# A change to a kernel

A Trainium2 kernel in raw Bass. Each change is traced through the code before it is run; then its result is given, and at the end why.

## The inputs

From the reference program:

~~~python
kernel_name = 'mk_gnn_preln_d1_gnn_r64_0878eb'
_drawn_inputs = setup_inputs
def setup_inputs(seed: int=0):
    np.random.seed(seed)
    _w = jnp.asarray
    def _rec_inputs():
        import jax
        import jax.numpy as jnp
        _gk = jax.random.key(seed)
        x = -0.000202 + 1 * jax.random.normal(jax.random.fold_in(_gk, 1), (100000, 64), jnp.float32)
        src = jax.random.randint(jax.random.fold_in(_gk, 2), (25000,), 0, 100000, jnp.int32)
        dst = jax.random.randint(jax.random.fold_in(_gk, 3), (25000,), 0, 100000, jnp.int32)
        _o = jnp.argsort(dst, stable=True)
        src = src[_o]
        dst = dst[_o]
        edge_attr_32 = 0.000189758 + 1.00013 * jax.random.normal(jax.random.fold_in(_gk, 11), (25000, 32), jnp.float32)
        return (x, src, dst, edge_attr_32)
    x, src, dst, edge_attr_32 = _rec_inputs()
    def _L0_gnn_setup():
        import jax, jax.numpy as jnp
        import numpy as np
        N_NODES = 100000
        N_EDGES = 25000
        NODE_F = 64
        EDGE_F = 32
        BN_EPS = 1e-05
        key = jax.random.key(seed)
        ks = jax.random.split(key, 8)
        in_dim = 2 * NODE_F + EDGE_F
        scale = 1.0 / np.sqrt(in_dim)
        return {'node_attrs': jax.random.normal(ks[0], (N_NODES, NODE_F), jnp.float32), 'edge_index': jax.random.randint(ks[1], (2, N_EDGES), 0, N_NODES, jnp.int64), 'edge_attrs': jax.random.normal(ks[2], (N_EDGES, EDGE_F), jnp.float32), 'W_f': jax.random.normal(ks[3], (in_dim, NODE_F), jnp.float32) * scale, 'b_f': jnp.zeros((NODE_F,), jnp.float32), 'W_s': jax.random.normal(ks[4], (in_dim, NODE_F), jnp.float32) * scale, 'b_s': jnp.zeros((NODE_F,), jnp.float32), 'gamma': jnp.ones((NODE_F,), jnp.float32), 'beta': jnp.zeros((NODE_F,), jnp.float32)}
    _L0_gnn_all = _L0_gnn_setup()
    _L0_gnn_in = {k: v for k, v in _L0_gnn_all.items() if k in ('W_f', 'b_f', 'W_s', 'b_s', 'gamma', 'beta')}
    del _L0_gnn_all
    return {'x': x, 'src': src, 'dst': dst, 'edge_attr_32': edge_attr_32, 'L0_gnn_W_f': _L0_gnn_in['W_f'], 'L0_gnn_b_f': _L0_gnn_in['b_f'], 'L0_gnn_W_s': _L0_gnn_in['W_s'], 'L0_gnn_b_s': _L0_gnn_in['b_s'], 'L0_gnn_gamma': _L0_gnn_in['gamma'], 'L0_gnn_beta': _L0_gnn_in['beta']}
def setup_inputs(seed=0):
    import zlib
    import numpy as np
    out = dict(_drawn_inputs(seed))
    spreads = {'L0_gnn_b_f': (0.0, 0.8),
     'L0_gnn_b_s': (0.0, 0.8),
     'L0_gnn_gamma': (1.0, 0.2),
     'L0_gnn_beta': (0.0, 0.1)}
    factors = {}
    for name, (base, spread) in spreads.items():
        noise = np.random.default_rng([zlib.crc32(name.encode()), seed]).standard_normal(out[name].shape)
        drawn = base * np.exp(spread * noise) if base else spread * noise
        out[name] = jnp.asarray(drawn.astype(out[name].dtype))
    for name, factor in factors.items():
        out[name] = (out[name] * factor).astype(out[name].dtype)
    return out
~~~

## The kernel

This version passes the check below. Parts that the changes do not touch are left out, as marked.

~~~python
from contextlib import ExitStack
import concourse.bass as bass
from concourse import mybir
F32 = mybir.dt.float32
BF16 = mybir.dt.bfloat16
I32 = mybir.dt.int32
ALU = mybir.AluOpType
ACT = mybir.ActivationFunctionType
AX = mybir.AxisListType
P = 128
NODES, EDGES, F, EF = 100000, 25000, 64, 32
EPS = 1e-5
TILES = 4
GATHERED = 2 * TILES
BULK = 16
ROWS = GATHERED + BULK
E_COLS = EDGES // P
E_REST = EDGES - P * E_COLS
ALL_TILES = E_COLS + 1
GROUPS = ALL_TILES // TILES
LAST = GROUPS - 1
N_ROWS = NODES // P
N_REST = NODES - P * N_ROWS
LAST_ROWS = N_ROWS - BULK * LAST
UNROLL = 6
ITERS = LAST // UNROLL
SKEW = 4
STEPS = GROUPS + SKEW
SLOTS = 3
G_SLOTS = 6
SPILL = 19
KEPT_ROWS = (GROUPS - SPILL) * BULK
ACC_FIRST = 8
CATCH_UP = (24, 32, 40)
ZERO_PARTS = 16
ZERO_EARLY = 5
DUMP = (TILES + 1) * P
assert ALL_TILES == TILES * GROUPS and ITERS * UNROLL == LAST and UNROLL % SLOTS == 0 and UNROLL % G_SLOTS == 0
assert 0 < LAST_ROWS < BULK
assert (SPILL + 1 + SKEW) % UNROLL == 0
S_BLK = 32
K_BLK = 32
BLOCKS = [(r, min(S_BLK, SPILL * BULK - r)) for r in range(0, SPILL * BULK, S_BLK)]
SPILLED_BLOCKS = len(BLOCKS)
BLOCKS += [(r, min(K_BLK, N_ROWS - r)) for r in range(SPILL * BULK, N_ROWS, K_BLK)]
NB = len(BLOCKS)
M_BUFS = 9
SQ_ROWS = 20
SQ_BUFS = 2
SQ_SPAN = 24
Y_ROWS = 32
BANK_ROWS = 8
PSUM_BANKS = 8
Y_FIRST = 4
Y_AHEAD = 2
SPLIT = 3
class Group:
    def __init__(self, it, off):
        self.it, self.off = it, off
    def back(self, n):
        return Group(self.it, self.off - n)
    @property
    def known(self):
        return isinstance(self.it, int)
    @property
    def n(self):
        return self.it * UNROLL + self.off
    def slot(self, ring):
        return self.off % ring
    def uses(self, ring):
        return self.it * (UNROLL // ring) + self.off // ring
    def exists(self):
        return not self.known or 0 <= self.n < GROUPS
    def nodes(self):
        return not self.known or SKEW <= self.n < STEPS
    @property
    def first_row(self):
        return 0 if self.exists() else GATHERED
    @property
    def end_row(self):
        return ROWS if self.nodes() else GATHERED
def wait_group(eng, sem, g, per=1):
    if not g.known or g.n >= 0:
        eng.wait_ge(sem, per * (g.n + 1) if per > 1 else g.n + 1)
def in_steps(g):
    return not g.known or 0 <= g.n < STEPS
def run_groups(eng, step, extra):
    for u in range(UNROLL):
        step(Group(0, u))
    with eng.Fori(1, ITERS) as it:
        for u in range(UNROLL):
            step(Group(it, u))
    for u in range(GROUPS - LAST + extra):
        step(Group(ITERS, u))
def build(nc, x, src, dst, ea, w_f, b_f, w_s, b_s, gamma, beta, out, msgs, y_spill):
# ... lines 96 to 99 left out
    with ExitStack() as outer:
        def sem(name):
            return outer.enter_context(nc.semaphore(name))
        def keep(name, shape, dt=F32):
            return outer.enter_context(nc.sbuf_tensor(name, shape, dt))
# ... lines 105 to 114 left out
def stage_one(nc, sem, x, src, dst, ea, w_f, b_f, w_s, b_s, msgs, y_spill,
              x_rows, ea_tiles, m_rows, y_kept, ones, ident, eps_col, one_col, msg_sum):
    with ExitStack() as ctx:
        def sb(name, shape, dt=F32):
            return ctx.enter_context(nc.sbuf_tensor(name, shape, dt))
        def ps(name, shape):
            return ctx.enter_context(nc.psum_tensor(name, shape, F32))
# ... lines 122 to 219 left out
        X_LAST, EA_LAST = 2, 3
        block = ctx.enter_context(nc.Block(no_gpsimd_drain=True))
        @block.sync
        def _(sp):
            for c, v in enumerate((src, dst)):
                sp.dma_start(ids[:, c, 0:E_COLS],
                             v[0:P * E_COLS].rearrange("(p t) -> p t", p=P)).then_inc(ids_main, 16)
            for c, v in enumerate((src, dst)):
                sp.dma_start(ids[0:E_REST, c, E_COLS:ALL_TILES],
                             v[P * E_COLS:EDGES].rearrange("(p t) -> p t", t=1)).then_inc(ids_rest, 16)
                sp.dma_start(ids[E_REST:P, c, E_COLS:ALL_TILES],
                             v[0:P - E_REST].rearrange("(p t) -> p t", t=1)).then_inc(ids_rest, 16)
            sp.wait_ge(w_cleared, 1)
            for c, (w, b) in enumerate(((w_f, b_f), (w_s, b_s))):
                cols = slice(c * F, (c + 1) * F)
                sp.dma_start(w_z[0:F, cols], w[0:F, :]).then_inc(w_loaded, 16)
# ... lines 236 to 240 left out
            def load_nodes(g):
                slot = g.slot(SLOTS)
                wait_group(sp, y_done, g.back(SLOTS))
                if g.known and g.n == STEPS - 1:
                    sp.dma_start(xn[:, slot, 0:LAST_ROWS, :],
                                 x_rows[:, BULK * LAST:N_ROWS, :]).then_inc(x_loaded[slot], 16)
                    sp.dma_start(xn[0:N_REST, slot, LAST_ROWS, :],
                                 x[P * N_ROWS:NODES, :]).then_inc(x_loaded[slot], 16)
                else:
                    sp.dma_start(xn[:, slot, :, :],
                                 x_rows[:, bass.ds((g.n - SKEW) * BULK, BULK), :]).then_inc(x_loaded[slot], 16)
            def load_edges(g):
                slot = g.slot(SLOTS)
                wait_group(sp, ea_turned, g.back(SLOTS))
                if g.known and g.n == LAST:
                    sp.dma_start(eas[:, slot, 0:TILES - 1, :],
                                 ea_tiles[:, E_COLS - TILES + 1:E_COLS, :]).then_inc(ea_loaded[slot], 16)
# ... lines 258 to 264 left out
            def load(g):
                if g.nodes():
                    load_nodes(g)
                if g.exists():
                    load_edges(g)
            whole = N_ROWS // BULK * BULK
            def zero_table(u):
                n = whole // ZERO_PARTS
                sp.dma_start(m_rows[:, u * n:(u + 1) * n, :].rearrange("p (n r) f -> p n (r f)", r=BULK),
                              zeros[:, :].unsqueeze(1).to_broadcast([P, n // BULK, BULK * F])
                              ).then_inc(table_zeroed, 16)
                if u == ZERO_PARTS - 1:
                    sp.dma_start(m_rows[:, whole:N_ROWS, :],
                                  zeros[:, 0:(N_ROWS - whole) * F].rearrange("p (r f) -> p r f", f=F)
                                  ).then_inc(table_zeroed, 16)
                    over = (N_REST + DUMP) // 96
                    sp.dma_start(msgs[P * N_ROWS:NODES + DUMP, :].rearrange("(p r) f -> p (r f)", p=96),
                                  zeros[0:96, 0:over * F]).then_inc(table_zeroed, 16)
# ... lines 283 to 286 left out
            for u in range(SLOTS, UNROLL + 1):
                end = min(ZERO_PARTS, 2 * ZERO_EARLY + 1 + 3 * (u - SLOTS))
                for k in range(done, end):
                    zero_table(k)
# ... lines 291 to 299 left out
        def _(pool):
            pool.sem_inc(slots_free, UNROLL - 1)
            pool.memset(ident[:, :], 0.0).then_inc(masks_set, 1)
            pool.memset(upto[:, :], 1.0).then_inc(masks_set, 1)
            pool.wait_ge(masks_set, 2)
            pool.affine_select(out=ident[:, :], in_=ident[:, :], compare_op=ALU.not_equal, fill=1.0,
                               base=0, pattern=[[-1, P]], channel_multiplier=1).then_inc(masks_made, 1)
            pool.affine_select(out=upto[:, :], in_=upto[:, :], compare_op=ALU.is_ge, fill=0.0,
                               base=0, pattern=[[-1, P]], channel_multiplier=1).then_inc(masks_made, 1)
            def gather(n, tiles):
                if n >= G_SLOTS:
                    pool.wait_ge(centred, n - G_SLOTS + 1)
                for j in tiles:
                    for c in range(2):
                        pool.indirect_dma_start(
                            xg[:, n % G_SLOTS, 2 * j + c, :], None, x,
                            bass.IndirectOffsetOnAxis(ap=ids[:, c, n * TILES + j:n * TILES + j + 1], axis=0),
                        ).then_inc(gathered[n % G_SLOTS], 16)
            def accumulate(n):
                pool.wait_ge(comb_copied, n + 1)
                pool.wait_ge(target_done, n + 1)
                if n:
                    pool.wait_ge(accumulated, 16 * TILES * n)
                pool.sem_inc(slots_free, 1)
                for j in range(TILES):
                    pool.indirect_dma_start(
                        msgs, bass.IndirectOffsetOnAxis(ap=target[:, n % UNROLL, j:j + 1], axis=0),
                        comb[:, n % UNROLL, j, :], None, compute_op=ALU.add,
                    ).then_inc(accumulated, 16)
            pool.wait_ge(ids_main, 32)
            behind = 0
            for n in range(GROUPS):
                if n == LAST:
                    pool.wait_ge(ids_rest, 64)
                gather(n, range(0, TILES // 2))
                if n in CATCH_UP:
                    accumulate(behind)
                    behind += 1
                gather(n, range(TILES // 2, TILES))
                if n == ACC_FIRST:
                    pool.wait_ge(table_zeroed, 16 * (ZERO_PARTS + 2))
                if n >= ACC_FIRST:
                    accumulate(behind)
                    behind += 1
            for n in range(behind, GROUPS):
                accumulate(n)
            pool.wait_ge(accumulated, 16 * ALL_TILES)
        @block.vector
        def _(dve):
# ... lines 349 to 355 left out
            dve.wait_ge(masks_made, 2)
            dve.tensor_reduce(small[:, 0:1], upto[:, :], AX.X, ALU.add).then_inc(prep, 1)
            dve.wait_ge(prep, 1)
            for j in range(TILES):
                dve.tensor_scalar(dump_row[:, j:j + 1], small[:, 0:1], float(NODES + P * j - 1), None, ALU.add)
            dve.tensor_scalar(small[:, 1:2], small[:, 0:1], float(E_REST) + 0.5, None, ALU.is_lt)
            dve.tensor_scalar(small[:, 2:3], small[:, 0:1], float(NODES + TILES * P - 1), None, ALU.add)
            dve.tensor_copy(src_f[:, :], ids[:, 0, :]).then_inc(prep, 1)
            dve.wait_ge(prep, 2)
# ... lines 365 to 368 left out
            dve.tensor_scalar(src_f[:, E_COLS:ALL_TILES], small[:, 3:4], small[:, 1:2], small[:, 2:3],
                              ALU.mult, ALU.add).then_inc(prep, 1)
            dve.wait_ge(prep, 4)
            dve.tensor_copy(ident_b[:, :], ident[:, :])
# ... lines 373 to 380 left out
            def stage_sources(g):
                wait_group(dve, target_done, g.back(UNROLL))
                dve.tensor_copy(own_b[:, g.slot(UNROLL), :, :], src_b[:, :, bass.ds(g.n * TILES, TILES)])
                dve.tensor_copy(own[:, g.slot(UNROLL), :],
                                src_f[:, bass.ds(g.n * TILES, TILES)]).then_inc(own_staged, 1)
            def less_mean(g, rows, x_of):
                n = rows.stop - rows.start
                return dve.scalar_tensor_tensor(
                    out=xc[:, g.slot(2), rows, :], in0=row_sum[:, rows].unsqueeze(2).to_broadcast([P, n, F]),
                    scalar=-1.0 / F, in1=x_of, op0=ALU.mult, op1=ALU.add)
            def centre_nodes(g):
                slot, rows = g.slot(SLOTS), slice(GATHERED, ROWS)
                extra = 16 * (X_LAST - 1) if g.known and g.n == STEPS - 1 else 0
                dve.wait_ge(x_loaded[slot], 16 * (g.uses(SLOTS) - len(range(slot, SKEW, SLOTS))) + 16 + extra)
                wait_group(dve, centred, g.back(1))
                dve.tensor_reduce(row_sum[:, rows], xn[:, slot, :, :], AX.X, ALU.add).then_inc(nodes_summed, 1)
                wait_group(dve, nodes_summed, g.back(SKEW))
                wait_group(dve, y_done, g.back(2))
                ins = less_mean(g, rows, xn[:, slot, :, :])
                if not g.exists():
                    ins.then_inc(centred, 1)
            def centre_edges(g):
                slot, rows = g.slot(G_SLOTS), slice(0, GATHERED)
                dve.wait_ge(gathered[slot], 16 * GATHERED * g.uses(G_SLOTS) + 16 * GATHERED)
                wait_group(dve, centred, g.back(1))
                dve.tensor_reduce(row_sum[:, rows], xg[:, slot, :, :], AX.X, ALU.add).then_inc(edges_summed, 1)
                wait_group(dve, edges_summed, g)
                wait_group(dve, z_turned, g.back(2))
                less_mean(g, rows, xg[:, slot, :, :]).then_inc(centred, 1)
            def sum_squares(g):
                wait_group(dve, squared, g)
                wait_group(dve, lnv_done, g.back(1))
                rows = slice(g.first_row, g.end_row)
                dve.tensor_reduce(row_ssq[:, rows], sq[:, rows, :], AX.X, ALU.add).then_inc(ssq_done, 1)
            def count_not_later(g, b):
                if b == 0:
                    wait_group(dve, src_spread, g)
                    wait_group(dve, later_done, g.back(1))
                ins = dve.scalar_tensor_tensor(
                    out=not_later[:, b, :], in0=ps_src[:, b, :], scalar=own[:, g.slot(UNROLL), b:b + 1],
                    in1=upto[:, :], op0=ALU.is_equal, op1=ALU.mult, accum_out=no_later[:, b:b + 1])
                if b == TILES - 1:
                    ins.then_inc(not_later_done, 1)
            def targets(g):
                rows = own[:, g.slot(UNROLL), :]
                wait_group(dve, same_done, g)
                wait_group(dve, not_later_done, g)
                dve.tensor_tensor(later[:, :], matches[:, :], no_later[:, :], ALU.subtract).then_inc(later_done, 1)
                wait_group(dve, moved_done, g.back(1))
                dve.tensor_tensor(gap[:, :], dump_row[:, :], rows, ALU.subtract).then_inc(gap_done, 1)
                wait_group(dve, later_done, g)
                wait_group(dve, gap_done, g)
# ... lines 433 to 436 left out
                wait_group(dve, slots_free, g)
                dve.tensor_tensor(target[:, g.slot(UNROLL), :], moved[:, :], rows, ALU.add).then_inc(target_done, 1)
            def softplus(g):
                wait_group(dve, spl_done, g)
                wait_group(dve, msg_done, g.back(1))
                wait_group(dve, gate_done, g.back(1))
                dve.scalar_tensor_tensor(out=soft[:, :, :], in0=ps_v[g.slot(2)][:, :, :], scalar=0.0, in1=spl[:, :, :],
                                         op0=ALU.max, op1=ALU.add).then_inc(soft_done, 1)
            def normalise(g):
                wait_group(dve, rstd_done, g)
                rows = slice(g.first_row, g.end_row)
                h = xc[:, g.slot(2), rows, :]
                dve.scalar_tensor_tensor(out=h, in0=h, scalar=0.0,
                                         in1=row_rstd[:, rows].unsqueeze(2)
                                         .to_broadcast([P, g.end_row - g.first_row, F]),
                                         op0=ALU.max, op1=ALU.mult).then_inc(h_done, 1)
            def residual(g, spill, part):
                if not g.nodes():
                    if part == TILES - 1:
                        dve.sem_inc(y_done, 1)
                    return
                if part == 0:
                    wait_group(dve, h_done, g)
# ... lines 460 to 462 left out
                row = (g.n - SKEW) * BULK - (0 if spill else SPILL * BULK) + part * n
                rows = slice(GATHERED + part * n, GATHERED + (part + 1) * n)
                of_x = slice(part * n, (part + 1) * n)
                ins = dve.tensor_tensor(y_kept[:, bass.ds(row, n), :], xc[:, g.slot(2), rows, :],
                                        xn[:, g.slot(SLOTS), of_x, :], ALU.add)
                if part == TILES - 1:
                    ins.then_inc(y_done, 1)
            def message(g):
                wait_group(dve, gate_done, g)
                wait_group(dve, comb_done, g.back(1))
                dve.tensor_tensor(msg[:, :, :], gate[:, :, :], soft[:, :, F:2 * F], ALU.mult).then_inc(msg_done, 1)
            def step(g, spill):
# ... lines 475 to 494 left out
                if g.back(2).exists():
                    softplus(g.back(2))
            step(Group(0, 0), True)
            dve.wait_ge(w_loaded, 16 * (4 + 2 * TILES + 2))
            dve.tensor_scalar(w_z[:, 0:F], w_z[:, 0:F], -1.0, None, ALU.mult)
# ... lines 500 to 510 left out
            for k in range(SPLIT):
                if k == 0:
                    ins = dve.tensor_scalar(b_cast[:, :], b_part[:, k, :], ident[0:SPLIT, k:k + 1], None, ALU.mult)
                else:
                    ins = dve.scalar_tensor_tensor(out=b_cast[:, :], in0=b_part[:, k, :],
                                                   scalar=ident[0:SPLIT, k:k + 1], in1=b_cast[:, :],
                                                   op0=ALU.mult, op1=ALU.add)
                ins.then_inc(prep, 1)
                dve.wait_ge(prep, 14 + k)
            for u in range(1, UNROLL):
                step(Group(0, u), True)
            first_kept = (SPILL + 1 + SKEW) // UNROLL
            with dve.Fori(1, first_kept) as it:
                for u in range(UNROLL):
                    step(Group(it, u), True)
            with dve.Fori(first_kept, ITERS) as it:
                for u in range(UNROLL):
                    step(Group(it, u), False)
            for u in range(STEPS - LAST + 1):
                step(Group(ITERS, u), False)
            dve.wait_ge(comb_done, GROUPS)
            dve.tensor_reduce(msg_sum[:, :], ps_sum[:, :, :].rearrange("p t f -> p f t"), AX.X,
                              ALU.add).then_inc(sum_kept, 1)
        @block.scalar
        def _(act):
# ... lines 536 to 544 left out
            def square(g):
                wait_group(act, centred, g)
                wait_group(act, ssq_done, g.back(1))
                rows = slice(g.first_row, g.end_row)
                act.activation(sq[:, rows, :], xc[:, g.slot(2), rows, :], ACT.Square).then_inc(squared, 1)
            def rstd(g):
                wait_group(act, ssq_done, g)
                wait_group(act, rstd_done, g.back(1))
                rows = slice(g.first_row, g.end_row)
                act.activation(row_lnv[:, rows], row_ssq[:, rows], ACT.Ln, bias=eps_col[:, 0:1],
                               scale=1.0 / F).then_inc(lnv_done, 1)
                wait_group(act, lnv_done, g)
                wait_group(act, h_done, g.back(1))
                act.activation(row_rstd[:, rows], row_lnv[:, rows], ACT.Exp, scale=-0.5).then_inc(rstd_done, 1)
            def gates(g):
                wait_group(act, soft_done, g)
                wait_group(act, msg_done, g.back(1))
                act.activation(gate[:, :, :], soft[:, :, 0:F], ACT.Exp, scale=-1.0).then_inc(gate_done, 1)
            def copy_turned(g):
                wait_group(act, ea_turned, g)
                wait_group(act, v_done, g.back(1))
                act.activation(ea_t[:, :], ps_e, ACT.Copy).then_inc(ea_copied, 1)
                wait_group(act, z_turned, g)
                act.activation(z_t[:, :, :], ps_z[:, :, :], ACT.Copy).then_inc(z_copied, 1)
            def softplus_log(g):
                wait_group(act, v_done, g)
                wait_group(act, soft_done, g.back(1))
                act.activation(spl[:, :, :], ps_v[g.slot(2)][:, :, :], ACT.Abs).then_inc(spl_steps, 1)
                act.wait_ge(spl_steps, 2 * g.n + 1)
                act.activation(spl[:, :, :], spl[:, :, :], ACT.Exp, scale=-1.0).then_inc(spl_steps, 1)
                act.wait_ge(spl_steps, 2 * g.n + 2)
                act.activation(spl[:, :, :], spl[:, :, :], ACT.Ln, bias=one_col[:, 0:1]).then_inc(spl_done, 1)
# ... lines 577 to 589 left out
            def copy_comb(g):
                wait_group(act, comb_done, g)
                wait_group(act, slots_free, g)
                act.activation(comb[:, g.slot(UNROLL), :, :], ps_c, ACT.Copy).then_inc(comb_copied, 1)
            def spill(g):
                wait_group(act, y_done, g)
                row = (g.n - SKEW) * BULK
                act.dma_start(y_spill[:, bass.ds(row, BULK), :],
                              y_kept[:, bass.ds(row, BULK), :]).then_inc(spilled, 16)
            def step(g, spills):
# ... lines 600 to 611 left out
                if g.back(2).exists():
                    same_source(g.back(2))
                if spills and g.back(1).nodes():
                    spill(g.back(1))
            for u in range(UNROLL):
                step(Group(0, u), True)
            first_kept = (SPILL + 1 + SKEW) // UNROLL
            with act.Fori(1, first_kept) as it:
                for u in range(UNROLL):
                    step(Group(it, u), True)
            with act.Fori(first_kept, ITERS) as it:
                for u in range(UNROLL):
                    step(Group(it, u), False)
            for u in range(STEPS - LAST + 1):
                step(Group(ITERS, u), False)
            act.wait_ge(spilled, 16 * SPILL)
        @block.tensor
        def _(pe):
            pe.wait_ge(masks_made, 2)
            pe.wait_ge(consts, 1)
            pe.wait_ge(prep, 16)
            pe.matmul(ps_sum[:, :, :].rearrange("p t f -> p (t f)"), zeros[:, 0:P], zeros[:, 0:TILES * F], start=True, stop=True,
                      skip_group_check=True).then_inc(sum_started, 1)
            def turn_edges(g):
                extra = 16 * (EA_LAST - 1) if g.known and g.n == LAST else 0
                pe.wait_ge(ea_loaded[g.slot(SLOTS)], 16 * g.uses(SLOTS) + 16 + extra)
                wait_group(pe, ea_copied, g.back(1))
                wait_group(pe, comb_copied, g.back(2))
                pe.transpose(ps_e, eas[:, g.slot(SLOTS), :, :].rearrange("p t f -> p (t f)"),
                             ident[:, :]).then_inc(ea_turned, 1)
            def spread_sources(g):
                wait_group(pe, same_done, g.back(1))
                wait_group(pe, not_later_done, g.back(1))
                wait_group(pe, own_staged, g)
                for j in range(TILES):
                    for c in range(2):
                        ins = pe.matmul(ps_src[:, j, :], own_b[:, g.slot(UNROLL), c, j:j + 1].to_broadcast([P, P]),
                                        ident_b[:, :], start=(c == 0), stop=(c == 1))
                ins.then_inc(src_spread, 1)
            def turn_z(g):
                wait_group(pe, h_done, g)
                wait_group(pe, z_copied, g.back(1))
                for j in range(TILES):
                    ins = pe.transpose(ps_z[:, j, :],
                                       xc[:, g.slot(2), 2 * j:2 * j + 2, :].rearrange("p c f -> p (c f)"),
                                       ident[:, :])
                ins.then_inc(z_turned, 1)
            def products(g):
                wait_group(pe, soft_done, g.back(2))
                v = ps_v[g.slot(2)]
                wait_group(pe, ea_copied, g)
                wait_group(pe, z_copied, g)
                pe.matmul(v[:, :, :], ones_r[:, :], b_cast[:, :].unsqueeze(1).to_broadcast([SPLIT, TILES, 2 * F]),
                          start=True, stop=True)
                pe.matmul(v[:, :, :], ea_t[:, :], w_e[:, :, :], start=False, stop=True, skip_group_check=True)
                for j in range(TILES):
                    ins = pe.matmul(v[:, j, :], z_t[:, j, :], w_z[:, :], start=False, stop=True,
                                    skip_group_check=True)
                ins.then_inc(v_done, 1)
            def combine(g):
# ... lines 672 to 674 left out
                for j in range(TILES):
                    for b in range(j + 1):
                        pe.matmul(ps_c[:, j, :], same[:, b, j, :], msg[:, b, :], start=(b == 0), stop=(b == j))
                last = g.known and g.n == LAST
                whole = TILES - 1 if last else TILES
                ins = pe.matmul(ps_sum[:, 0:whole, :], ones[:, :], msg[:, 0:whole, :], start=False, stop=True,
                                skip_group_check=True)
                if last:
                    ins = pe.matmul(ps_sum[:, whole, :], real[:, :], msg[:, whole, :], start=False, stop=True,
                                    skip_group_check=True)
                ins.then_inc(comb_done, 1)
            def step(g):
                if g.back(3).exists():
                    combine(g.back(3))
                if g.back(1).exists():
                    turn_z(g.back(1))
                    turn_edges(g.back(1))
                    products(g.back(1))
                    spread_sources(g.back(1))
            run_groups(pe, step, 3)
def stage_two(nc, sem, msgs, y_spill, gamma, beta, out, m_rows, out_rows, y_kept, ones, ident, eps_col, msg_sum):
    with ExitStack() as ctx:
        def sb(name, shape, dt=F32):
            return ctx.enter_context(nc.sbuf_tensor(name, shape, dt))
        m_buf = sb("m_buf", [P, M_BUFS, max(n for _, n in BLOCKS), F])
        m_rest = sb("m_rest", [N_REST, F])
        sq_acc = sb("sq_acc", [P, SQ_ROWS, F])
        sq_row = sb("sq_row", [P, F])
        gam = sb("gam", [P, F])
        bet = sb("bet", [P, F])
        mean = sb("mean", [P, F])
        mean2 = sb("mean2", [P, F])
        var = sb("var", [P, F])
        lnv = sb("lnv", [P, F])
        scale = sb("scale", [P, F])
        shift = sb("shift", [P, F])
        part = sb("part", [P, SPLIT, F], BF16)
        left = sb("left", [P, SPLIT, F])
        shift_row = sb("shift_row", [P, F], BF16)
        ones_b = sb("ones_b", [SPLIT, P], BF16)
        gram_diag = sb("gram_diag", [P, 2, F])
        ps_all = ctx.enter_context(nc.psum_tensor("ps_all", [P, 2 * Y_ROWS, F], F32))
        ps_sq = [ps_all[:, i * SQ_SPAN:i * SQ_SPAN + SQ_ROWS, :] for i in range(SQ_BUFS)]
        ps_tot = ps_all[:, SQ_BUFS * SQ_SPAN, :]
        ps_gram = ps_all[:, SQ_BUFS * SQ_SPAN + BANK_ROWS:SQ_BUFS * SQ_SPAN + BANK_ROWS + 2, :].rearrange(
            "p r f -> p (r f)")
        m_loaded = [sem(f"m_loaded{i}") for i in range(M_BUFS)]
        rest_loaded = sem("rest_loaded")
        affine_loaded = sem("affine_loaded")
        y_loaded = [sem(f"y_loaded{i}") for i in range(SPILLED_BLOCKS)]
        block_squared = sem("block_squared")
        acc_cleared = sem("acc_cleared")
        block_added = sem("block_added")
        acc_reduced = sem("acc_reduced")
        block_crossed = sem("block_crossed")
        diag_taken = sem("diag_taken")
        total_ready = sem("total_ready")
        var_ready = sem("var_ready")
        ln_ready = sem("ln_ready")
        rstd_ready = sem("rstd_ready")
        chain = sem("chain")
        shift_ready = sem("shift_ready")
        split_done = sem("split_done")
        scaled = sem("scaled")
        y_taken = sem("y_taken")
        y_summed = sem("y_summed")
        added = sem("added")
        rest_done = sem("rest_done")
        stored = [sem(f"stored{i}") for i in range(M_BUFS)]
        rest_stored = sem("rest_stored")
        def squared_rows(b):
            n = BLOCKS[b][1]
            return BANK_ROWS if b == NB - 1 else n * SQ_ROWS // S_BLK
        held = list(range(NB - M_BUFS, NB))
        order = held + list(range(SPILLED_BLOCKS, NB - M_BUFS)) + list(range(SPILLED_BLOCKS))
        assert len(order) == NB
        rest_row = (LAST - SPILL) * BULK + LAST_ROWS
        def buf_of(i):
            return order[i] % M_BUFS if i < M_BUFS else order[i % M_BUFS] % M_BUFS
        def loads_of(i):
            b = buf_of(i)
            return len([k for k in range(NB) if k % M_BUFS == b]) + len(
                [k for k in range(M_BUFS, i + 1) if buf_of(k) == b])
        def stores_of(i):
            return len([k for k, _, _ in y_parts if k <= i and buf_of(k) == buf_of(i)])
        def y_of(b):
            n = BLOCKS[b][1]
            r0 = BLOCKS[b if b >= SPILLED_BLOCKS else order[takes[b]]][0] - SPILL * BULK
            return y_kept[:, r0:r0 + n, :]
        takes = {}
        for b in sorted(range(SPILLED_BLOCKS), key=lambda b: -BLOCKS[b][1]):
            takes[b] = min(i for i in range(NB) if order[i] >= SPILLED_BLOCKS and i not in takes.values()
                           and BLOCKS[order[i]][1] >= BLOCKS[b][1])
        y_loads = sorted(takes, key=lambda b: takes[b])
        def part_rows(i):
            return {0: BANK_ROWS, 1: Y_ROWS // 2, NB - 2: BANK_ROWS, NB - 1: BANK_ROWS}.get(i, Y_ROWS)
        y_parts = [(i, r, min(part_rows(i), BLOCKS[b][1] - r)) for i, b in enumerate(order)
                   for r in range(0, BLOCKS[b][1], part_rows(i))]
        def sums_of(i):
            return len([k for k, _, _ in y_parts if k <= i])
        bank_of = []
        for _, _, n in y_parts:
            bank_of.append(sum((m + BANK_ROWS - 1) // BANK_ROWS for _, _, m in y_parts[:len(bank_of)]) % PSUM_BANKS)
            assert bank_of[-1] * BANK_ROWS + n <= PSUM_BANKS * BANK_ROWS
        def banks(k):
            return set(range(bank_of[k], bank_of[k] + (y_parts[k][2] + BANK_ROWS - 1) // BANK_ROWS))
        def ps_y(k):
            return ps_all[:, bank_of[k] * BANK_ROWS:bank_of[k] * BANK_ROWS + y_parts[k][2], :]
        def held_by(k):
            return max([j + 1 for j in range(k) if banks(j) & banks(k)], default=0)
        block = ctx.enter_context(nc.Block())
        @block.sync
        def _(sp):
            for b, (r0, n) in enumerate(BLOCKS):
                if b == M_BUFS:
                    sp.dma_start(m_rest[:, :], msgs[P * N_ROWS:NODES, :]).then_inc(rest_loaded, 16)
                    for to, row in ((gam, gamma), (bet, beta)):
                        sp.dma_start(to[:, :], row.rearrange("(a f) -> a f", a=1).to_broadcast([P, F])
                                     ).then_inc(affine_loaded, 16)
                if b >= M_BUFS:
                    sp.wait_ge(block_squared, b - M_BUFS + 1)
                    sp.wait_ge(block_crossed, b - M_BUFS + 1)
                sp.dma_start(m_buf[:, b % M_BUFS, 0:n, :], m_rows[:, r0:r0 + n, :]).then_inc(m_loaded[b % M_BUFS], 16)
            def load_y(b):
                r0, n = BLOCKS[b]
                sp.wait_ge(y_taken, sums_of(takes[b]))
                sp.dma_start(y_of(b), y_spill[:, r0:r0 + n, :]).then_inc(y_loaded[b], 16)
            for b in y_loads[:Y_AHEAD]:
                load_y(b)
            for i in range(M_BUFS, NB):
                r0, n = BLOCKS[order[i]]
                sp.wait_ge(stored[buf_of(i)], 16 * stores_of(i - M_BUFS))
                sp.dma_start(m_buf[:, buf_of(i), 0:n, :], m_rows[:, r0:r0 + n, :]).then_inc(m_loaded[buf_of(i)], 16)
                for b in y_loads[Y_AHEAD + i - M_BUFS:Y_AHEAD + i - M_BUFS + 1]:
                    load_y(b)
        @block.scalar
        def _(act):
            for b in range(NB):
                n = squared_rows(b)
                if b >= SQ_BUFS:
                    act.wait_ge(block_added, b - SQ_BUFS + 1)
                act.wait_ge(m_loaded[b % M_BUFS], 16 * (b // M_BUFS + 1))
                act.activation(ps_sq[b % SQ_BUFS][:, 0:n, :], m_buf[:, b % M_BUFS, 0:n, :], ACT.Square
                               ).then_inc(block_squared, 1)
            act.wait_ge(var_ready, 1)
            act.activation(lnv[:, :], var[:, :], ACT.Ln, bias=eps_col[:, 0:1]).then_inc(ln_ready, 1)
            act.wait_ge(ln_ready, 1)
            act.activation(var[:, :], lnv[:, :], ACT.Exp, scale=-0.5).then_inc(rstd_ready, 1)
            for k, (i, r, n) in enumerate(y_parts):
                r0 = BLOCKS[order[i]][0] + r
                act.wait_ge(added, k + 1)
                act.dma_start(out_rows[:, r0:r0 + n, :], m_buf[:, buf_of(i), r:r + n, :]).then_inc(stored[buf_of(i)], 16)
            act.wait_ge(rest_done, 3)
            act.dma_start(out[P * N_ROWS:NODES, :], m_rest[:, :]).then_inc(rest_stored, 16)
            for k in range(M_BUFS):
                last = max(i for i in range(NB) if buf_of(i) == k)
                act.wait_ge(stored[k], 16 * stores_of(last))
            act.wait_ge(rest_stored, 16)
        @block.tensor
        def _(pe):
            def cross(rows, w, start):
                return pe.matmul(ps_gram[0:w, 0:w], rows, rows, start=start, stop=True, skip_group_check=True)
            for b in range(NB):
                pe.wait_ge(m_loaded[b % M_BUFS], 16 * (b // M_BUFS + 1))
                n = BLOCKS[b][1]
                for r in range(squared_rows(b), n, 2):
                    w = min(2, n - r)
                    ins = cross(m_buf[:, b % M_BUFS, r:r + w, :].rearrange("p r f -> p (r f)"), w * F,
                                b == 0 and r == squared_rows(0))
                ins.then_inc(block_crossed, 1)
                if b == M_BUFS:
                    pe.wait_ge(rest_loaded, 16)
                    cross(m_rest[:, :], F, False)
            def add_rows(k):
                i, r, n = y_parts[k]
                for c in range(0, n, BANK_ROWS):
                    w = min(BANK_ROWS, n - c)
                    ins = pe.matmul(ps_y(k)[:, c:c + w, :], ident[:, :], y_of(order[i])[:, r + c:r + c + w, :],
                                    start=True, stop=False, skip_group_check=True)
                ins.then_inc(y_taken, 1)
            def add_shift(k):
                _, _, n = y_parts[k]
                for c in range(0, n, BANK_ROWS):
                    w = min(BANK_ROWS, n - c)
                    ins = pe.matmul(ps_y(k)[:, c:c + w, :], ones_b[:, :],
                                    shift_row[0:SPLIT, :].unsqueeze(1).to_broadcast([SPLIT, w, F]),
                                    start=False, stop=True, skip_group_check=True)
                ins.then_inc(y_summed, 1)
            pe.wait_ge(acc_reduced, 1)
            pe.matmul(ps_tot, ones[:, :], sq_row[:, :], start=True, stop=False)
            pe.wait_ge(diag_taken, 1)
            for c in range(2):
                ins = pe.matmul(ps_tot, ones[:, :], gram_diag[:, c, :], start=False, stop=(c == 1))
            ins.then_inc(total_ready, 1)
            for k in range(Y_FIRST):
                add_rows(k)
            pe.wait_ge(split_done, SPLIT)
            for k in range(Y_FIRST):
                add_shift(k)
            for k in range(Y_FIRST, len(y_parts)):
                b = order[y_parts[k][0]]
                if b < SPILLED_BLOCKS:
                    pe.wait_ge(y_loaded[b], 16)
                if held_by(k):
                    pe.wait_ge(added, held_by(k))
                add_rows(k)
                add_shift(k)
        @block.vector
        def _(dve):
            dve.memset(ones_b[:, :], 1.0)
            dve.memset(sq_acc[:, :, :], 0.0).then_inc(acc_cleared, 1)
            dve.tensor_scalar(mean[:, :], msg_sum[:, :], 1.0 / NODES, None, ALU.mult).then_inc(chain, 1)
            dve.wait_ge(chain, 1)
            dve.tensor_tensor(mean2[:, :], mean[:, :], mean[:, :], ALU.mult).then_inc(chain, 1)
            dve.wait_ge(acc_cleared, 1)
            for b in range(NB):
                n = squared_rows(b)
                dve.wait_ge(block_squared, b + 1)
                if b:
                    dve.wait_ge(block_added, b)
                dve.tensor_tensor(sq_acc[:, 0:n, :], sq_acc[:, 0:n, :], ps_sq[b % SQ_BUFS][:, 0:n, :],
                                  ALU.add).then_inc(block_added, 1)
            dve.wait_ge(block_added, NB)
            dve.tensor_reduce(sq_row[:, :], sq_acc[:, :, :].rearrange("p r f -> p f r"), AX.X,
                              ALU.add).then_inc(acc_reduced, 1)
            dve.wait_ge(block_crossed, NB)
            dve.tensor_tensor(gram_diag[:, :, :].rearrange("p r f -> p (r f)"), ps_gram, ident[:, :],
                              ALU.mult).then_inc(diag_taken, 1)
            dve.wait_ge(chain, 2)
            dve.wait_ge(total_ready, 1)
            dve.scalar_tensor_tensor(out=var[:, :], in0=ps_tot, scalar=1.0 / NODES, in1=mean2[:, :],
                                     op0=ALU.mult, op1=ALU.subtract).then_inc(var_ready, 1)
            dve.wait_ge(rstd_ready, 1)
            dve.wait_ge(affine_loaded, 32)
            dve.tensor_tensor(scale[:, :], var[:, :], gam[:, :], ALU.mult).then_inc(chain, 1)
            dve.wait_ge(chain, 3)
            dve.tensor_tensor(mean2[:, :], mean[:, :], scale[:, :], ALU.mult).then_inc(chain, 1)
            dve.wait_ge(chain, 4)
            dve.tensor_tensor(shift[:, :], bet[:, :], mean2[:, :], ALU.subtract).then_inc(shift_ready, 1)
            dve.wait_ge(shift_ready, 1)
            for k in range(SPLIT):
                dve.tensor_copy(part[:, k, :], shift[:, :] if k == 0 else left[:, k, :]).then_inc(chain, 1)
                dve.wait_ge(chain, 5 + 2 * k)
                if k < SPLIT - 1:
                    dve.tensor_tensor(left[:, k + 1, :], shift[:, :] if k == 0 else left[:, k, :], part[:, k, :],
                                      ALU.subtract).then_inc(chain, 1)
                    dve.wait_ge(chain, 6 + 2 * k)
            for k in range(SPLIT):
                if k == 0:
                    ins = dve.tensor_scalar(shift_row[:, :], part[:, k, :], ident[:, k:k + 1], None, ALU.mult)
                else:
                    ins = dve.scalar_tensor_tensor(out=shift_row[:, :], in0=part[:, k, :], scalar=ident[:, k:k + 1],
                                                   in1=shift_row[:, :], op0=ALU.mult, op1=ALU.add)
                ins.then_inc(split_done, 1)
                dve.wait_ge(split_done, k + 1)
            for k, (i, r, n) in enumerate(y_parts):
                m = m_buf[:, buf_of(i), r:r + n, :]
                dve.wait_ge(m_loaded[buf_of(i)], 16 * loads_of(i))
                dve.tensor_tensor(m, m, scale[:, :].unsqueeze(1).to_broadcast([P, n, F]), ALU.mult).then_inc(scaled, 1)
                dve.wait_ge(scaled, k + 1)
                dve.wait_ge(y_summed, k + 1)
                dve.tensor_tensor(m, m, ps_y(k), ALU.add).then_inc(added, 1)
            dve.tensor_tensor(m_rest[:, :], m_rest[:, :], scale[0:N_REST, :], ALU.mult).then_inc(rest_done, 1)
            dve.wait_ge(rest_done, 1)
            dve.tensor_tensor(m_rest[:, :], m_rest[:, :], y_kept[0:N_REST, rest_row, :], ALU.add).then_inc(rest_done, 1)
            dve.wait_ge(rest_done, 2)
            dve.tensor_tensor(m_rest[:, :], m_rest[:, :], shift[0:N_REST, :], ALU.add).then_inc(rest_done, 1)
_INS = ["x", "src", "dst", "edge_attr_32", "L0_gnn_W_f", "L0_gnn_b_f", "L0_gnn_W_s", "L0_gnn_b_s",
        "L0_gnn_gamma", "L0_gnn_beta"]
def kernel(**inputs):
    import numpy as _np
    import concourse.bacc as _bacc
    from concourse.bass_utils import run_bass_kernel_spmd as _run
    nc = _bacc.Bacc("TRN2", target_bir_lowering=False, num_devices=1)
    arrays, args = {}, []
    for name in _INS:
        a = _np.ascontiguousarray(inputs[name])
        arrays[f"in_{name}_dram"] = a
        args.append(nc.dram_tensor(f"in_{name}_dram", a.shape, mybir.dt.from_np(a.dtype), kind="ExternalInput").ap())
    out = nc.dram_tensor("out_dram", (NODES, F), F32, kind="ExternalOutput").ap()
    msgs = nc.dram_tensor("msgs_dram", (NODES + DUMP, F), F32, kind="Internal").ap()
    y_spill = nc.dram_tensor("y_spill_dram", (P, SPILL * BULK, F), F32, kind="Internal").ap()
    build(nc, *args, out, msgs, y_spill)
    r = _run(nc, [arrays], core_ids=[0])
    return r.results[0]["out_dram"]
~~~

## The check

Each version is built for the chip and then run in the instruction-level simulator with its race detector on. The run must end, and the outputs must be finite and agree with the reference within bounds. A version can fail by a data race, a semaphore race, a deadlock, NaN or inf, wrong values, a read of memory that it has not written, or a refusal by the build. The simulator fills memory that was never written with NaN and refuses most reads of bytes that still belong to an earlier tile.

## Change 1, to the kernel above

~~~diff
--- before.py
+++ after.py
@@ -46,12 +46,12 @@
 NB = len(BLOCKS)
 M_BUFS = 9
 SQ_ROWS = 20
-SQ_BUFS = 2
-SQ_SPAN = 24
+SQ_BANKS = (4, 5, 6)
 Y_ROWS = 32
 BANK_ROWS = 8
 PSUM_BANKS = 8
 Y_FIRST = 4
+Y_BLOCK = 12
 Y_AHEAD = 2
 SPLIT = 3
 class Group:
@@ -698,7 +698,7 @@
             return ctx.enter_context(nc.sbuf_tensor(name, shape, dt))
         m_buf = sb("m_buf", [P, M_BUFS, max(n for _, n in BLOCKS), F])
         m_rest = sb("m_rest", [N_REST, F])
-        sq_acc = sb("sq_acc", [P, SQ_ROWS, F])
+        sq_acc = sb("sq_acc", [P, BANK_ROWS, F])
         sq_row = sb("sq_row", [P, F])
         gam = sb("gam", [P, F])
         bet = sb("bet", [P, F])
@@ -714,17 +714,17 @@
         ones_b = sb("ones_b", [SPLIT, P], BF16)
         gram_diag = sb("gram_diag", [P, 2, F])
         ps_all = ctx.enter_context(nc.psum_tensor("ps_all", [P, 2 * Y_ROWS, F], F32))
-        ps_sq = [ps_all[:, i * SQ_SPAN:i * SQ_SPAN + SQ_ROWS, :] for i in range(SQ_BUFS)]
-        ps_tot = ps_all[:, SQ_BUFS * SQ_SPAN, :]
-        ps_gram = ps_all[:, SQ_BUFS * SQ_SPAN + BANK_ROWS:SQ_BUFS * SQ_SPAN + BANK_ROWS + 2, :].rearrange(
-            "p r f -> p (r f)")
+        ps_sq = [ps_all[:, i * BANK_ROWS:(i + 1) * BANK_ROWS, :] for i in SQ_BANKS]
+        last_bank = (PSUM_BANKS - 1) * BANK_ROWS
+        ps_gram = ps_all[:, last_bank:last_bank + 2, :].rearrange("p r f -> p (r f)")
+        ps_tot = ps_all[:, last_bank + 2, :]
         m_loaded = [sem(f"m_loaded{i}") for i in range(M_BUFS)]
         rest_loaded = sem("rest_loaded")
         affine_loaded = sem("affine_loaded")
         y_loaded = [sem(f"y_loaded{i}") for i in range(SPILLED_BLOCKS)]
-        block_squared = sem("block_squared")
+        rows_squared = sem("rows_squared")
         acc_cleared = sem("acc_cleared")
-        block_added = sem("block_added")
+        rows_added = sem("rows_added")
         acc_reduced = sem("acc_reduced")
         block_crossed = sem("block_crossed")
         diag_taken = sem("diag_taken")
@@ -745,6 +745,10 @@
         def squared_rows(b):
             n = BLOCKS[b][1]
             return BANK_ROWS if b == NB - 1 else n * SQ_ROWS // S_BLK
+        chunks = [(b, r, min(BANK_ROWS, squared_rows(b) - r)) for b in range(NB)
+                  for r in range(0, squared_rows(b), BANK_ROWS)]
+        def chunks_of(b):
+            return len([c for c in chunks if c[0] <= b])
         held = list(range(NB - M_BUFS, NB))
         order = held + list(range(SPILLED_BLOCKS, NB - M_BUFS)) + list(range(SPILLED_BLOCKS))
         assert len(order) == NB
@@ -792,7 +796,7 @@
                         sp.dma_start(to[:, :], row.rearrange("(a f) -> a f", a=1).to_broadcast([P, F])
                                      ).then_inc(affine_loaded, 16)
                 if b >= M_BUFS:
-                    sp.wait_ge(block_squared, b - M_BUFS + 1)
+                    sp.wait_ge(rows_squared, chunks_of(b - M_BUFS))
                     sp.wait_ge(block_crossed, b - M_BUFS + 1)
                 sp.dma_start(m_buf[:, b % M_BUFS, 0:n, :], m_rows[:, r0:r0 + n, :]).then_inc(m_loaded[b % M_BUFS], 16)
             def load_y(b):
@@ -809,13 +813,12 @@
                     load_y(b)
         @block.scalar
         def _(act):
-            for b in range(NB):
-                n = squared_rows(b)
-                if b >= SQ_BUFS:
-                    act.wait_ge(block_added, b - SQ_BUFS + 1)
+            for k, (b, r, n) in enumerate(chunks):
+                if k >= len(ps_sq):
+                    act.wait_ge(rows_added, k - len(ps_sq) + 1)
                 act.wait_ge(m_loaded[b % M_BUFS], 16 * (b // M_BUFS + 1))
-                act.activation(ps_sq[b % SQ_BUFS][:, 0:n, :], m_buf[:, b % M_BUFS, 0:n, :], ACT.Square
-                               ).then_inc(block_squared, 1)
+                act.activation(ps_sq[k % len(ps_sq)][:, 0:n, :], m_buf[:, b % M_BUFS, r:r + n, :], ACT.Square
+                               ).then_inc(rows_squared, 1)
             act.wait_ge(var_ready, 1)
             act.activation(lnv[:, :], var[:, :], ACT.Ln, bias=eps_col[:, 0:1]).then_inc(ln_ready, 1)
             act.wait_ge(ln_ready, 1)
@@ -832,19 +835,6 @@
             act.wait_ge(rest_stored, 16)
         @block.tensor
         def _(pe):
-            def cross(rows, w, start):
-                return pe.matmul(ps_gram[0:w, 0:w], rows, rows, start=start, stop=True, skip_group_check=True)
-            for b in range(NB):
-                pe.wait_ge(m_loaded[b % M_BUFS], 16 * (b // M_BUFS + 1))
-                n = BLOCKS[b][1]
-                for r in range(squared_rows(b), n, 2):
-                    w = min(2, n - r)
-                    ins = cross(m_buf[:, b % M_BUFS, r:r + w, :].rearrange("p r f -> p (r f)"), w * F,
-                                b == 0 and r == squared_rows(0))
-                ins.then_inc(block_crossed, 1)
-                if b == M_BUFS:
-                    pe.wait_ge(rest_loaded, 16)
-                    cross(m_rest[:, :], F, False)
             def add_rows(k):
                 i, r, n = y_parts[k]
                 for c in range(0, n, BANK_ROWS):
@@ -860,18 +850,33 @@
                                     shift_row[0:SPLIT, :].unsqueeze(1).to_broadcast([SPLIT, w, F]),
                                     start=False, stop=True, skip_group_check=True)
                 ins.then_inc(y_summed, 1)
+            def cross(rows, w, start):
+                return pe.matmul(ps_gram[0:w, 0:w], rows, rows, start=start, stop=True, skip_group_check=True)
+            for b in range(NB):
+                pe.wait_ge(m_loaded[b % M_BUFS], 16 * (b // M_BUFS + 1))
+                n = BLOCKS[b][1]
+                for r in range(squared_rows(b), n, 2):
+                    w = min(2, n - r)
+                    ins = cross(m_buf[:, b % M_BUFS, r:r + w, :].rearrange("p r f -> p (r f)"), w * F,
+                                b == 0 and r == squared_rows(0))
+                ins.then_inc(block_crossed, 1)
+                if b == M_BUFS:
+                    pe.wait_ge(rest_loaded, 16)
+                    cross(m_rest[:, :], F, False)
+                if Y_BLOCK <= b < Y_BLOCK + Y_FIRST:
+                    add_rows(b - Y_BLOCK)
             pe.wait_ge(acc_reduced, 1)
             pe.matmul(ps_tot, ones[:, :], sq_row[:, :], start=True, stop=False)
             pe.wait_ge(diag_taken, 1)
             for c in range(2):
                 ins = pe.matmul(ps_tot, ones[:, :], gram_diag[:, c, :], start=False, stop=(c == 1))
             ins.then_inc(total_ready, 1)
-            for k in range(Y_FIRST):
-                add_rows(k)
+            pe.wait_ge(rows_added, len(chunks))
+            add_rows(Y_FIRST)
             pe.wait_ge(split_done, SPLIT)
-            for k in range(Y_FIRST):
+            for k in range(Y_FIRST + 1):
                 add_shift(k)
-            for k in range(Y_FIRST, len(y_parts)):
+            for k in range(Y_FIRST + 1, len(y_parts)):
                 b = order[y_parts[k][0]]
                 if b < SPILLED_BLOCKS:
                     pe.wait_ge(y_loaded[b], 16)
@@ -887,14 +892,13 @@
             dve.wait_ge(chain, 1)
             dve.tensor_tensor(mean2[:, :], mean[:, :], mean[:, :], ALU.mult).then_inc(chain, 1)
             dve.wait_ge(acc_cleared, 1)
-            for b in range(NB):
-                n = squared_rows(b)
-                dve.wait_ge(block_squared, b + 1)
-                if b:
-                    dve.wait_ge(block_added, b)
-                dve.tensor_tensor(sq_acc[:, 0:n, :], sq_acc[:, 0:n, :], ps_sq[b % SQ_BUFS][:, 0:n, :],
-                                  ALU.add).then_inc(block_added, 1)
-            dve.wait_ge(block_added, NB)
+            for k, (_, _, n) in enumerate(chunks):
+                dve.wait_ge(rows_squared, k + 1)
+                if k:
+                    dve.wait_ge(rows_added, k)
+                dve.tensor_tensor(sq_acc[:, 0:n, :], sq_acc[:, 0:n, :], ps_sq[k % len(ps_sq)][:, 0:n, :],
+                                  ALU.add).then_inc(rows_added, 1)
+            dve.wait_ge(rows_added, len(chunks))
             dve.tensor_reduce(sq_row[:, :], sq_acc[:, :, :].rearrange("p r f -> p f r"), AX.X,
                               ALU.add).then_inc(acc_reduced, 1)
             dve.wait_ge(block_crossed, NB)
~~~

### Trace

1. The diff, hunk by hunk.
- Constants: `SQ_BUFS`, `SQ_SPAN` removed; `SQ_BANKS = (4, 5, 6)`, `Y_BLOCK = 12` added.
- `sq_acc` shrinks to 8 rows.
- `ps_sq` becomes three 8-row slices; `ps_gram` moves to rows 56:58, `ps_tot` to row 58.
- `block_squared`, `block_added` renamed `rows_squared`, `rows_added`.
- `chunks`, `chunks_of` added.
- SP reload waits on `chunks_of(b - M_BUFS)`.
- ScalarE squares per chunk.
- TensorE: `add_rows(0..3)` move into the cross loop at b = 12..15; `add_rows(4)` follows a wait on `rows_added`; `add_shift` covers 0..4.
- VectorE adds per chunk.

2. Numbers. `N_ROWS` = 781, `SPILL * BULK` = 304. Spilled blocks: nine of 32 rows and one of 16, so `SPILLED_BLOCKS` = 10. Kept rows 304..780: 477 = 14 × 32 + 29, so 15 blocks and `NB` = 25. `squared_rows`: 20 for a 32-row block, 10 for block 9, 8 for block 24. Chunks: 8, 8, 4; block 9 gives 8, 2; block 24 gives 8. Total 23 × 3 + 2 + 1 = 72. One row is 64 fp32 = 256 B, so 8 rows are one 2 KiB bank; `ps_all` is 64 rows, all 8 banks. Layout before: `ps_tot` row 48 (bank 6), `ps_gram` rows 56:58 (bank 7). Layout after: squares in banks 4, 5, 6; both `ps_gram` and `ps_tot` in bank 7.

3. Parts. `order` = 16..24, 10..15, 0..9. i = 0 (block 16) gives four 8-row parts, k = 0..3, in banks 0, 1, 2, 3. i = 1 (block 17) gives two 16-row parts: k = 4 in banks 4, 5; k = 5 in banks 6, 7. i = 2 gives k = 6 in banks 0..3.

4. Is the square ring ordered? ScalarE chunk k writes bank 4 + k % 3 after `rows_added >= k - 2`. For k = 3 the wait is 1, VectorE's add of chunk 0 out of bank 4. For k = 40 it is 38, chunk 37, same slot 1. For k = 71 it is 69, chunk 68, slot 2. VectorE reads chunk k after `rows_squared >= k + 1`, and its own `sq_acc` chain is held by `dve.wait_ge(rows_added, k)`. Each semaphore has one incrementing engine. `acc_cleared` precedes the first add; every n ≤ 8 fits `sq_acc`. The ring is sound.

5. Does SP overwrite `m_buf` early? At b = 9 it waits `chunks_of(0)` = 3, at b = 18 `chunks_of(9)` = 29, at b = 24 `chunks_of(15)` = 47; each is the last chunk of that block. `block_crossed` still covers TensorE's reads. Rows 0..squared_rows are squared once each, the rest crossed once; the sum of squares is unchanged.

6. Are the early `add_rows(0..3)` safe? They write banks 0..3, which no ScalarE or VectorE instruction of stage two touches until `y_summed`. Their `start=True` clears bits in their own bank only, so the open gram group in bank 7 is unaffected; the Trainium skill, "PSUM — Partial Sum Buffer", gives the zero region as the one bank holding the output, on the quadrants written. They read `y_of(16)` = `y_kept` rows 192..223 (304 + 6 × 32 − 304), written by `residual` in stage one. The block boundary and `y_kept` allocation lie in `build`, which is left out. `y_taken` is still incremented in the order 0, 1, 2, 3, 4. SP's `load_y` for `takes` = 0 waits `sums_of(0)` = 4, so the overwrite of those rows follows `add_rows(3)`. No cycle arises: `add_rows` waits for nothing, and `load_y` comes after SP's block loop.

7. Is `add_rows(4)` safe? It writes banks 4, 5 after `pe.wait_ge(rows_added, len(chunks))` = 72, which covers all VectorE reads and, through `rows_squared`, all ScalarE writes. `add_shift(4)` finds the bits set by `add_rows(4)` and accumulates. That line closes it.

8. Is k = 5 safe on banks 6, 7? `held_by(5)` is 0, as no earlier part uses them. It follows `pe.wait_ge(split_done, SPLIT)`, which VectorE raises after `shift_ready`, `rstd_ready` and `var_ready`, the completion of the read of `ps_tot`. The gram read is behind `diag_taken`, waited earlier. k = 6 waits `added >= 4`. Ordered.

9. Bank 7 now holds two users. TensorE:
`pe.wait_ge(acc_reduced, 1)`, then `pe.matmul(ps_tot, ones[:, :], sq_row[:, :], start=True, stop=False)`, and only then `pe.wait_ge(diag_taken, 1)`.
VectorE:
`tensor_reduce(sq_row ...).then_inc(acc_reduced, 1)`, `dve.wait_ge(block_crossed, NB)`, then `tensor_tensor(gram_diag, ps_gram, ident, ALU.mult).then_inc(diag_taken, 1)`.
Does anything order the first `ps_tot` matmul against the read of `ps_gram`? The matmul waits only on `acc_reduced`; the read waits only on `block_crossed` = 25, raised by the cross of block 24, before that matmul. The matmul has no increment, and `diag_taken` is waited after it. Both instructions are released by the same event, the end of the reduce, or by the end of the last cross. The matmul writes bytes 512..767 of bank 7 on 128 partitions (`ones` as stationary); the read covers bytes 0..511 of bank 7 on 128 partitions. The bytes are disjoint, the bank and quadrants are the same. The Trainium skill, "PSUM — Partial Sum Buffer", states that a TensorE write and a VectorE read on one bank and quadrant collide even on disjoint columns, that colliding reads return wrong data, and that guarding must go by bank rather than address. In the passing version the matmul wrote bank 6 while the read was in bank 7, which is why no wait was needed there. After the change this pair is an unordered bank conflict on every schedule.

10. Accumulation bits in bank 7. The `start=True` on `ps_tot` clears bits across the bank but not data, and comes after the last cross in TensorE program order; matmuls complete in order, so the gram sums are finished and stay readable. The two later `ps_tot` matmuls find their columns set and add. All `cross` calls carry `stop=True`, so no gram group is left open. Values would be right apart from step 9.

11. Legality and space. Every ScalarE write is fp32 within one bank; the VectorE add has one PSUM input. SBUF use falls; the semaphore count is the same. `add_rows(0..4)` carry `stop=False` under `skip_group_check=True` while other banks are written; `ps_tot` alone is checked, and it shares a bank with no open group. No refusal follows from the printed lines.

12. Weighing. The ring, the reload waits, the early `add_rows` and the counts all close. One fault stands: the first `ps_tot` matmul and VectorE's read of `ps_gram` meet in bank 7 with no semaphore between them, before any output is produced. A pass would need the race detector to compare bytes only and ignore banks; how it compares is not shown, but a bank conflict is listed among the races. The forecast is a data race on PSUM bank 7.

Verdict before the run: it fails with a data race (chance of passing: 14 in 100).

### Result

The version failed with a data race.

~~~text
PsumBankConflict: PSUM bank conflict (core 0): DVE READ(ps_all) and the earlier PE WRITE(ps_all) both use PSUM bank 7, partitions 0-31, and nothing orders them: the earlier instruction is PE instruction #1630 and engine DVE is only synchronized with PE instructions through #1629.
Prior Instruction I-6146 :  PE Matmult wait:S[acc_reduced]>=1 out=[dt.float32@ps_all_set+3712:[[4096, 128], [1, 64]]] in=[dt.float32@sq_row_set:[[64, 128], [1, 64]], dt.float32@ones_set:[[128, 128], [1, 128]]] start_tensor_calc=True stop_tensor_calc=False tile_size=(128, 128) tile_position=(0, 0) 
Current Instruction I-6611 : DVE TensorTensor wait:S[block_crossed]>=25 out=[dt.float32@gram_diag_set:[[128, 128], [1, 128]]] in=[dt.float32@ps_all_set+3584:[[4096, 128], [1, 128]], dt.float32@ident_set:[[128, 128], [1, 128]]] op=AluOpType.mult  update:S[diag_taken]++1
~~~

## Trying a fix

Step 9 found it. I-6146 writes `ps_tot` at offset 3712, row 58; I-6611 reads `ps_gram` from 3584, row 56. Both lie in bank 7, and PE #1630 is that matmul. `diag_taken`, already raised by the read, must be waited before the matmul.

~~~diff
--- before.py
+++ after.py
@@ -867,6 +867,6 @@
                     add_rows(b - Y_BLOCK)
             pe.wait_ge(acc_reduced, 1)
+            pe.wait_ge(diag_taken, 1)
             pe.matmul(ps_tot, ones[:, :], sq_row[:, :], start=True, stop=False)
-            pe.wait_ge(diag_taken, 1)
             for c in range(2):
                 ins = pe.matmul(ps_tot, ones[:, :], gram_diag[:, c, :], start=False, stop=(c == 1))
~~~

All `ps_tot` matmuls now follow the read's completion. No cycle arises: the read needs `block_crossed` at 25 and the reduce, and neither needs a `ps_tot` matmul. Counts and space stay. Part 5 reaches bank 7 only after `split_done`, behind the `ps_tot` read. The risk left is a second fault hidden by the first, likeliest around the early `add_rows` and left-out stage-one lines; the ring and part orders close. Chance of passing: 91 in 100.

The patched version passed the check.

The run confirms the simulator raised no further fault once the `diag_taken` wait stood before the first `ps_tot` matmul; the patched version was not run on a chip. The patch cures the fault and keeps the square ring and early `add_rows`. It gives up that matmul's overlap with the `ps_gram` read. By the printed waits, returning `ps_tot` to row 48 would also do, since `acc_reduced` follows the last square read in bank 6; that was not run.

## Why change 1 failed

The deciding rule comes from the Trainium skill, "PSUM — Partial Sum Buffer": a TensorE write and a VectorE read must not use one bank and quadrant at once, even on disjoint columns. Before the change the same unordered pair was protected by separate banks. By the same page a chip is harmed when the two overlap: a collision error, and a read that mostly gets wrong data, which can reach the variance through `gram_diag` (not run on a chip).

The trace in hindsight. Step 9 decided it, naming the pair and the bank that the message reports. Three side remarks do not hold. Step 1 says that `ps_gram` moves to rows 56:58, but it was in those rows before the change, as step 2 has it; of the two, only `ps_tot` moved. Step 12 says that a bank conflict is listed among the races, and the check as printed lists no such item. Step 6 places the block boundary in `build`, while the two `nc.Block` contexts are opened in the printed lines of `stage_one` and `stage_two`. The counts hold on recount: 25 blocks, 72 chunks, and `chunks_of` 3, 29 and 47. The doubt in step 12, whether the detector compares bytes or banks, is settled by the message: it compares banks and partitions. Step 6 showed no semaphore between stage one's `y_kept` writes and the early `add_rows` reads and rested on the block boundary; the patched version keeps those early `add_rows` calls and the simulator raised no race on them. The trace named no second fault, and the run of the patched version showed none.

To carry over. When a change packs PSUM slices into a shared bank, list every TensorE write and every VectorE or ScalarE access of that bank and find an order by semaphores, direct or through other instructions, between every two on different engines that share a quadrant, since disjoint columns in one bank and quadrant still collide.
